# A change to a kernel

A Trainium2 kernel in raw Bass. Each change is traced through the code before it is run; then its result is given, and at the end why.

## The inputs

The reference program's inputs, by name, type and shape:

~~~text
x: float32 [32, 56, 128]
ctx_768: float32 [32, 1500, 96]
g_xattn: float32 [1]
g_ffn: float32 [1]
L0_xattn_Wq: float32 [128, 128]
L0_xattn_bq: float32 [128]
L0_xattn_Wk: float32 [96, 128]
L0_xattn_bk: float32 [128]
L0_xattn_Wv: float32 [96, 128]
L0_xattn_bv: float32 [128]
L0_xattn_Wo: float32 [128, 128]
L0_xattn_bo: float32 [128]
L0_ffn_Wg: float32 [128, 8]
L0_ffn_bg: float32 [8]
L0_ffn_W1: float32 [8, 128, 512]
L0_ffn_b1: float32 [8, 512]
L0_ffn_W2: float32 [8, 512, 128]
L0_ffn_b2: float32 [8, 128]
~~~

## The kernel

This version passes the check below. Parts that the changes do not touch are left out, as marked.

~~~python
from contextlib import ExitStack
import concourse.bass as bass
from concourse import mybir
F32 = mybir.dt.float32
F32R = mybir.dt.float32r
ALU = mybir.AluOpType
ACT = mybir.ActivationFunctionType
AX_X = mybir.AxisListType.X
P = 128
def gated_xattn_moe(nc, x, ctx, g_xattn, g_ffn, Wq, bq, Wk, bk, Wv, bv, Wo, bo,
                    Wg, bg, W1, b1, W2, b2, out):
    B, NQ, D = x.shape
    _, NK, KD = ctx.shape
    HEADS = 16
    HD = D // HEADS
    SCALE = float(HD) ** -0.5
    LN_EPS, GATE_EPS = 1e-5, 1e-12
    KT = 12
    KP = NK // KT
    HQ = HEADS * NQ
    HALF = HQ // 2
    SIDE = P // 2
    CR = KD + 1
    GT = 4
    NG = KT // GT
    CK = GT * KP
    MT = HQ // P
    MN = MT * NG
    PAIRS = HEADS // 2
    PQ = 2 * NQ
    VW = 32
    J, R = 4, 2
    TOK = B * NQ
    TT = TOK // P
    NE, HID = W1.shape[0], W1.shape[2]
    SL = HID // P
# ... lines 37 to 42 stand in the diff
    with ExitStack() as stack:
        def sb(name, shape, dt=F32):
            return stack.enter_context(nc.sbuf_tensor(name, shape, dt))
        def psum(name, shape):
            return stack.enter_context(nc.psum_tensor(name, shape, F32))
        def sem(name):
            return stack.enter_context(nc.semaphore(name))
        x1_dram = nc.dram_tensor("x1_scratch", [TOK, D], F32, kind="Internal").ap()
        scores_ps = psum("scores_ps", [P, 2, 2, 512])
        prep_ps = psum("prep_ps", [P, 2, 512])
        pv_ps = psum("pv_ps", [P, 512])
        misc_ps = psum("misc_ps", [P, 512])
        ident = sb("ident", [P, P])
        head_mask = sb("head_mask", [P, HEADS])
        side_mask = sb("side_mask", [P, HEADS // 2])
        minus_half = sb("minus_half", [NQ, 1])
        ln_eps_c = sb("ln_eps_c", [NQ, 1])
# ... lines 60 to 70 stand in the diff
        bo_b = sb("bo_b", [NQ, D])
        bo_gated = sb("bo_gated", [NQ, D])
        wg = sb("wg", [P, NE])
        wg_h = sb("wg_h", [P, NE], F32R)
# ... lines 75 to 79 left out
        w2 = sb("w2", [P, NU, D])
        b2_r = sb("b2_r", [2 * NE, D])
        b2_h = sb("b2_h", [2 * NE, D], F32R)
        b2_l = sb("b2_l", [2 * NE, D], F32R)
# ... lines 84 to 92 stand in the diff
        q_h = [sb(f"q_h{k}", [P, HEADS, NQ], F32R) for k in range(2)]
        q_lh = [sb(f"q_lh{k}", [P, 2, HEADS // 2, NQ], F32R) for k in range(2)]
        q_full = sb("q_full", [P, NQ])
        q_round = sb("q_round", [P, NQ], F32R)
        q_pair = sb("q_pair", [P, 2, NQ])
        val_all = sb("val_all", [P, 2, KT, PAIRS, VW])
        val = [val_all[0:KP, k] for k in range(2)]
        prob = [sb(f"prob{k}", [KP, HQ]) for k in range(2)]
        x_res = [sb(f"x_res{k}", [NQ, D]) for k in range(2)]
        x_bo = [sb(f"x_bo{k}", [NQ, D]) for k in range(2)]
        x1 = [sb(f"x1_{k}", [NQ, D]) for k in range(2)]
        xn = sb("xn", [NQ, D])
# ... lines 105 to 109 left out
        xn2 = sb("xn2", [NQ, D])
        part_max = sb("part_max", [P, MT, NG])
        neg_max = sb("neg_max", [P, MT])
        acc = sb("acc", [P, R, 2, NQ])
        den_inv = sb("den_inv", [NQ, HEADS])
        heads = sb("heads", [NQ, D])
# ... lines 116 to 135 left out
        early_loaded = sem("early_loaded")
# ... lines 137 to 147 left out
        weights_split = sem("weights_split")
        bo_ready = sem("bo_ready")
        b1_transposed = sem("b1_transposed")
# ... lines 151 to 154 left out
        ln_done = [sem(f"ln{n}_done") for n in (1, 2)]
        xn_transposed = sem("xn_transposed")
        xnT_copied = sem("xnT_copied")
        q_projected = sem("q_projected")
        q_copied = sem("q_copied")
        q_rounded = sem("q_rounded")
        q_split = sem("q_split")
# ... lines 162 to 169 stand in the diff
        k_copied = sem("k_copied")
# ... lines 171 to 179 stand in the diff
        exp_done = sem("exp_done")
        pv_done = sem("pv_done")
        acc_copied = sem("acc_copied")
# ... lines 183 to 192 left out
        x2_l_ready = sem("x2_l_ready")
# ... lines 194 to 223 left out
        def is_first(b):
            return isinstance(b, int) and b == 0
        def uses(b, k):
            return 16 * (b // 2) + 16 if isinstance(b, int) else 8 * (b - k) + 16
        block = stack.enter_context(nc.Block())
        @block.sync
        def _(sp):
            for b in range(2):
                sp.dma_start(x_res[b][:], x[b]).then_inc(x_res_loaded[b], 16)
                sp.dma_start(nat[b][:, :, 0:KD], ctx_v[b]).then_inc(nat_loaded[b], 16)
            def load_ctx(b, k):
# ... lines 235 to 245 stand in the diff
            def load_x(b, k):
                sp.wait_ge(x_bo_ready, b - 1)
                sp.wait_ge(ln_done[0], b - 1)
                sp.dma_start(x_res[k][:], x[b]).then_inc(x_res_loaded[k], 16)
            def main(b, k, ahead, more):
# ... lines 251 to 253 left out
                if ahead >= 1:
                    copy_keys(c, m)
                if not is_first(b):
# ... lines 257 to 264 stand in the diff
            sp.dma_start(w2[:], W2.rearrange("e (s p) d -> p (e s) d", p=P)).then_inc(w_loaded, 16)
            with sp.Fori(0, (B - 4) // 2) as i:
                main(2 * i + 1, 1, 2, True)
# ... lines 268 to 271 left out
            for k in range(2):
                sp.wait_ge(x1_stored[k], 16 * (B // 2))
            sp.dma_start(tok[:], x1_tok).then_inc(x1_loaded, 16)
            for n in range(4):
                sp.wait_ge(y_ready, n + 1)
                tiles = slice(4 * n, min(4 * n + 4, TT))
                sp.dma_start(out_tok[:, tiles], tok[:, tiles]).then_inc(out_stored, 16)
            sp.wait_ge(out_stored, 64)
        @block.gpsimd
        def _(pool):
            nc.gpsimd.memset(ident[:], 0.0).then_inc(blanks_ready, 1)
            for k in range(2):
                nc.gpsimd.memset(nat[k][:, :, KD:CR], 1.0).then_inc(ones_ready, 1)
# ... lines 285 to 294 left out
            nc.gpsimd.affine_select(out=head_mask[:], in_=head_mask[:], compare_op=ALU.is_ge, fill=0.0,
                                    base=0, pattern=[[-HD, HEADS]], channel_multiplier=1).then_inc(consts_ready, 1)
# ... lines 297 to 301 left out
            nc.gpsimd.affine_select(out=head_mask[:], in_=head_mask[:], compare_op=ALU.is_ge, fill=0.0,
                                    base=HD - 1, pattern=[[HD, HEADS]], channel_multiplier=-1).then_inc(consts_ready, 1)
# ... lines 304 to 316 left out
            def diagonals(b, k):
                pool.wait_ge(q_copied, b + 1)
# ... lines 319 to 324 left out
                for n in range(2):
                    last = nc.gpsimd.tensor_tensor(
                        out=q_lh[k][:, n],
                        in0=q_pair[:, n:n + 1, :].to_broadcast([P, HEADS // 2, NQ]),
                        in1=side_mask[:].rearrange("p (h a) -> p h a", a=1).to_broadcast([P, HEADS // 2, NQ]),
                        op=ALU.mult)
                last.then_inc(q_lh_ready, 1)
            def residual_bias(b, k, first):
                pool.wait_ge(x_res_loaded[k], uses(b, k))
                if not first:
                    pool.wait_ge(x1_ready, b - 1)
                    pool.wait_ge(x1_stored[k], uses(b, k) - 16)
                nc.gpsimd.tensor_tensor(out=x_bo[k][:], in0=x_res[k][:], in1=bo_gated[:],
# ... lines 338 to 341 left out
            for n, rows in ((0, slice(SIDE, P)), (1, slice(0, SIDE))):
                for k in range(2):
                    nc.gpsimd.memset(key_h1[k][n][rows].bitcast(F32), 1.0).then_inc(ones_ready, 1)
# ... lines 345 to 347 left out
            pool.wait_ge(ones_ready, 8)
            root(0, 2)
            pool.wait_ge(bo_ready, 1)
# ... lines 351 to 356 stand in the diff
                if ahead >= 1:
                    residual_bias(b + 1, 1 - k, is_first(b))
                if ahead >= 2:
# ... lines 360 to 362 left out
            pool.wait_ge(scored, KT * B)
            pool.wait_ge(w_loaded, 32)
            for e in range(NE):
                nc.gpsimd.tensor_copy(w1_h[:, e], w1[:, e]).then_inc(w1_h_ready, 1)
                pool.wait_ge(w1_h_ready, e + 1)
                nc.gpsimd.tensor_tensor(out=w1_l[:, e], in0=w1[:, e], in1=w1_h[:, e].bitcast(F32),
                                        op=ALU.subtract).then_inc(w1_split, 1)
        @block.scalar
        def _(act):
            H0, H1 = slice(0, SIDE), slice(SIDE, P)
            for dst, src in ((wk_rows[0:KD, :], Wk), (wk_rows[KD:CR, :], row(bk)),
                             (wq[:, 0, :], Wq), (wq[:, 1, H0], Wq[:, H1]), (wq[:, 1, H1], Wq[:, H0]),
                             (bq_c[:, 0:1], column(bq)), (bq_c[H0, 1:2], column(bq)[H1]), (bq_c[H1, 1:2], column(bq)[H0]),
                             (wv_rows[0:KD, :], Wv), (wv_rows[KD:CR, :], row(bv)),
                             (gate_in[:, 0:1], row(g_xattn).to_broadcast([P, 1])),
                             (gate_in[:, 1:2], row(g_ffn).to_broadcast([P, 1])),
                             (bo_b[:], row(bo).to_broadcast([NQ, D]))):
                act.dma_start(dst, src).then_inc(early_loaded, 16)
            for dst, src in ((wo[:], Wo), (wg[:], Wg), (bg_b[:], row(bg).to_broadcast([P, NE])),
# ... lines 382 to 396 stand in the diff
            def copy_xnT(b):
                act.wait_ge(xn_transposed, b + 1)
                nc.scalar.activation(xnT[:], misc_ps[:, 0:NQ], ACT.Copy).then_inc(xnT_copied, 1)
            def copy_q(b):
                act.wait_ge(q_projected, b + 1)
                if not is_first(b):
                    act.wait_ge(q_lh_ready, b)
                nc.scalar.activation(q_pair[:], misc_ps[:, P + NQ:P + 2 * NQ].rearrange("p (a q) -> p a q", a=1)
# ... lines 405 to 415 stand in the diff
                                     misc_ps[0:KP, :].rearrange("k (t p d) -> k t p d", t=GT, d=2 * HD),
                                     ACT.Copy).then_inc(val_copied, 1)
            def finish_acc(b):
                act.wait_ge(pv_done, KT * b + KT)
                nc.scalar.activation(acc[:].rearrange("p r a q -> p (r a q)"), pv_ps[:, 0:R * PQ],
                                     ACT.Copy).then_inc(acc_copied, 1)
            def finish_heads(b):
                act.wait_ge(heads_transposed, b + 1)
                nc.scalar.activation(headsT[:], misc_ps[:, 0:NQ], ACT.Copy).then_inc(headsT_copied, 1)
            def tokens_high(b):
                act.wait_ge(x2_transposed, b + 1)
# ... lines 427 to 450 stand in the diff
                        act.wait_ge(pv_done, KT * b + t - 1)
                    nc.scalar.activation(prob[t % 2][:].rearrange("p (n q) -> p n q", n=2),
                                         scores_ps[0:KP, t % 2, :, 0:HALF], ACT.Exp,
# ... lines 454 to 481 stand in the diff
            tokens_high(B - 1)
            act.wait_ge(gate_step, 3)
            nc.scalar.activation(lexp[:], logit[:], ACT.Exp).then_inc(gate_exp, 1)
            with act.Fori(0, CH) as n:
                for u in range(NU):
# ... lines 487 to 489 left out
                    nc.scalar.activation(gelu[:, u % 3, :], scores_ps[:, (u % 4) // 2, u % 2, 0:HALF], ACT.Gelu,
                                         bias=b1_c[:, u:u + 1]).then_inc(gelu_done, 1)
                act.wait_ge(summed, NU * n + NU)
                nc.scalar.activation(sumT[:, bass.ds(n * HALF, HALF)], pv_ps[:, 0:HALF],
                                     ACT.Copy).then_inc(sum_copied, 1)
        @block.vector
        def _(dve):
            H0, H1 = slice(0, SIDE), slice(SIDE, P)
            def norm_stats(n, src, b):
                nc.vector.bn_stats(stats[n][:], src).then_inc(ln_stats[n], 1)
                dve.wait_ge(ln_stats[n], b + 1)
            def norm_var(n):
                nc.vector.bn_aggr(mean_var[n][:], stats[n][:]).then_inc(ln_var[n], 1)
            def norm_apply(n, dst, src, b):
# ... lines 504 to 522 stand in the diff
                dve.wait_ge(q_rounded, b + 1)
                nc.vector.tensor_tensor(q_pair[H0, 0, :], q_full[H0], q_round[H0].bitcast(F32), ALU.subtract)
                nc.vector.tensor_tensor(q_pair[H1, 1, :], q_full[H1], q_round[H1].bitcast(F32), ALU.subtract
                                        ).then_inc(q_split, 1)
            def reduce_chunk(b, n):
                dve.wait_ge(max_scored, MN * b + n + 1)
                nc.vector.reduce_max(part_max[:, n // NG, n % NG:n % NG + 1], prep_ps[:, n % 2, 0:CK],
                                     AX_X).then_inc(max_reduced, 1)
# ... lines 531 to 541 stand in the diff
                nc.vector.reciprocal(den_inv[:].rearrange("q (n a) -> q n a", a=1),
                                     misc_ps[0:NQ, :].rearrange("q (n w) -> q n w", w=VW)[:, :, 2 * HD:2 * HD + 1]
                                     ).then_inc(den_ready, 1)
# ... lines 545 to 552 left out
            def residual(b, k):
                dve.wait_ge(projected, b + 1)
                dve.wait_ge(x_bo_ready, b + 1)
                nc.vector.scalar_tensor_tensor(out=x1[k][:], in0=misc_ps[0:NQ, 0:D], scalar=gate_tanh[0:NQ, 0:1],
# ... lines 557 to 559 left out
            def tokens_low(b):
                dve.wait_ge(x2_h_ready, b + 1)
                cols = bass.ds(b * NQ, NQ)
                nc.vector.tensor_tensor(x2_l[:, cols], misc_ps[:, 0:NQ], x2_h[:, cols].bitcast(F32), ALU.subtract
                                        ).then_inc(x2_l_ready, 1)
            def load_stats(b, k):
                dve.wait_ge(x_res_loaded[k], uses(b, k))
                norm_stats(0, x_res[k][:], b)
# ... lines 568 to 614 stand in the diff
                        if t == 5:
                            residual(b - 1, m)
                            if ahead == 0:
# ... lines 618 to 644 stand in the diff
            norm_var(1)
            norm_apply(1, xn2[:], x1[1][:], B - 1)
            tokens_low(B - 1)
# ... lines 648 to 655 left out
            step(nc.vector.tensor_tensor(logit[:], misc_ps[:, 0:TT * NE].rearrange("p (t e) -> p t e", e=NE),
# ... lines 657 to 659 left out
            step(nc.vector.tensor_tensor(logit[:], logit[:], over_experts(lmax[:]), ALU.subtract))
# ... lines 661 to 682 left out
            step(nc.vector.tensor_tensor(gate_hl[:, :, NE:2 * NE], gates[:], gate_hl[:, :, 0:NE].bitcast(F32),
                                         ALU.subtract))
            for n in range(4):
                w = min(4, TT - 4 * n) * P
                dve.wait_ge(gates_transposed, n + 1)
                nc.vector.tensor_copy(gT2[:, 512 * n:512 * n + w], prep_ps[0:2 * NE, n % 2, 0:w]
                                      ).then_inc(gates_copied, 1)
            with dve.Fori(0, CH) as n:
                for u in range(NU):
# ... lines 692 to 696 left out
                    nc.vector.tensor_tensor(gated[:, u % 3, :], prep_ps[:, (u // SL) % 2, 0:HALF], gelu[:, u % 3, :],
                                            ALU.mult).then_inc(gated_done, 1)
            dve.wait_ge(x1_loaded, 16)
            for n in range(4):
                dve.wait_ge(y_transposed, n + 1)
                w = min(4, TT - 4 * n)
                tiles = tok[:, 4 * n:4 * n + w, :].rearrange("p t d -> p (t d)")
                nc.vector.scalar_tensor_tensor(out=tiles, in0=scores_ps[:, n // 2, n % 2, 0:w * P],
                                               scalar=gate_tanh[:, 1:2], in1=tiles,
                                               op0=ALU.mult, op1=ALU.add).then_inc(y_ready, 1)
# ... lines 707 to 721 stand in the diff
                last.then_inc(ctx_transposed, 1)
            def transpose_xn(b):
                nc.tensor.transpose(misc_ps[:, 0:NQ], xn[:], ident[0:NQ, 0:NQ]).then_inc(xn_transposed, 1)
            def project_q(b):
                pe.wait_ge(xnT_copied, 1 if is_first(b) else b + 2)
                for n in range(2):
                    last = mm(misc_ps[:, P + n * NQ:P + (n + 1) * NQ], wq[:, n, :], xnT[:], start=True, stop=True)
# ... lines 729 to 755 stand in the diff
                    pe.wait_ge(q_h_ready, b + 1)
                    pe.wait_ge(k_l_ready, NG * b + 2)
                elif n == 1:
                    pe.wait_ge(k_l_ready, NG * b + 3)
                else:
                    pe.wait_ge(max_reduced, MN * b + n - 1)
                g = n % NG
                mm(prep_ps[:, n % 2, 0:CK], q_h[k][:].rearrange("p h q -> p (h q)")[:, n // NG * P:(n // NG + 1) * P],
# ... lines 764 to 782 stand in the diff
                mm(o, key_hl[k][n][:, t, :], q_lh[k][:, n].rearrange("p h q -> p (h q)"), start=True, stop=False)
                last = mm(o, key_h1[k][n][:, t, :],
                          q_h[k][:].rearrange("p h q -> p (h q)")[:, n * HALF:(n + 1) * HALF],
                          start=False, stop=True)
                if n == 1:
                    last.then_inc(scored, 1)
            def value_tile(b, k, t, first):
                pe.wait_ge(exp_done, KT * b + t + 1)
                if t == 0:
                    pe.wait_ge(val_copied, NG * b + NG)
                    if not first:
                        pe.wait_ge(acc_copied, b)
                for r in range(R):
                    for j in range(J):
                        p = J * r + j
                        last = mm(pv_ps[VW * j:VW * j + VW, r * PQ:(r + 1) * PQ], val[k][:, t, p, :],
                                  prob[t % 2][:, p * PQ:(p + 1) * PQ], start=(t == 0 and r == 0), stop=(t == KT - 1),
                                  skip_group_check=True)
                last.then_inc(pv_done, 1)
            def transpose_acc(b):
                for r in range(R):
                    for a in range(2):
                        n = 2 * r + a
                        last = nc.tensor.transpose(misc_ps[0:NQ, n * P:(n + 1) * P], acc[:, r, a, :], ident[:])
                last.then_inc(acc_transposed, 1)
            def transpose_heads(b):
                nc.tensor.transpose(misc_ps[:, 0:NQ], heads[:], ident[0:NQ, 0:NQ]).then_inc(heads_transposed, 1)
            def project(b):
                pe.wait_ge(headsT_copied, b + 1)
                mm(misc_ps[0:NQ, 0:D], headsT[:], wo[:], start=True, stop=True).then_inc(projected, 1)
            def transpose_x2(b):
                nc.tensor.transpose(misc_ps[:, 0:NQ], xn2[:], ident[0:NQ, 0:NQ]).then_inc(x2_transposed, 1)
            pe.wait_ge(consts_ready, 1)
# ... lines 816 to 878 stand in the diff
                        if t == 2:
                            transpose_acc(b - 1)
                        if t == 3:
# ... lines 882 to 902 stand in the diff
            pe.wait_ge(x2_l_ready, B - 1)
            transpose_acc(B - 1)
            pe.wait_ge(heads_ready, B)
            transpose_heads(B - 1)
            project(B - 1)
# ... lines 908 to 914 stand in the diff
                mm(o, x2_h[:, t * P:(t + 1) * P], wg_l[:], start=False, stop=False)
                last = mm(o, x2_l[:, t * P:(t + 1) * P], wg_h[:], start=False, stop=True)
            last.then_inc(logits_done, 1)
            pe.wait_ge(gate_step, GATE_STEPS)
            for n in range(4):
# ... lines 920 to 922 left out
                for t in range(4 * n, 4 * n + w):
                    last = nc.tensor.transpose(prep_ps[0:2 * NE, n % 2, (t % 4) * P:(t % 4 + 1) * P],
                                               gate_hl[:, t, :].bitcast(F32), ident[:])
                last.then_inc(gates_transposed, 1)
# ... lines 927 to 929 left out
            with pe.Fori(0, CH) as n:
                tokens = bass.ds(n * HALF, HALF)
                def hidden(u):
                    e, s = u // SL, u % SL
                    o = scores_ps[:, (u % 4) // 2, u % 2, 0:HALF]
                    wh = w1_h[:, e, s * P:(s + 1) * P]
                    mm(o, wh, x2_h[:, tokens], start=True, stop=False)
                    mm(o, wh, x2_l[:, tokens], start=False, stop=False)
# ... lines 938 to 963 left out
            for n in range(4):
                pe.wait_ge(sum_copied, min(4, (4 * n + 4) * P // HALF + 1))
                w = min(4, TT - 4 * n)
                for t in range(4 * n, 4 * n + w):
                    last = nc.tensor.transpose(scores_ps[:, n // 2, n % 2, (t % 4) * P:(t % 4 + 1) * P],
                                               sumT[:, t * P:(t + 1) * P], ident[:])
                last.then_inc(y_transposed, 1)
# ... lines 971 to 990 left out
~~~

## The check

Each version is built for the chip and then run in the instruction-level simulator with its race detector on. The run must end, and the outputs must be finite and agree with the reference within bounds. A version can fail by a data race, a semaphore race, a deadlock, NaN or inf, wrong values, a read of memory that it has not written, or a refusal by the build. The simulator fills memory that was never written with NaN and refuses most reads of bytes that still belong to an earlier tile.

## Change 1, to the kernel above

~~~diff
--- before.py
+++ after.py
@@ -37,6 +37,7 @@
     NU = NE * SL
     CH = TOK // HALF
     TOP = 2
+    VALUE_STEPS = (0, 5, 6)
     GATE_STEPS = 19
     EARLY_LOADS, LATE_LOADS = 13, 6
     assert KT * KP == NK and MT * P == HQ and TT * P == TOK and CH * HALF == TOK and D == P
@@ -60,11 +61,7 @@
         wq = sb("wq", [P, 2, D])
         bq_c = sb("bq_c", [P, 2])
         wk_rows = sb("wk_rows", [CR, D])
-        wk_h = sb("wk_h", [CR, D], F32R)
-        wk_l = sb("wk_l", [CR, D], F32R)
         wv_rows = sb("wv_rows", [CR, D])
-        wv_h = sb("wv_h", [CR, D], F32R)
-        wv_l = sb("wv_l", [CR, D], F32R)
         wo = sb("wo", [P, D])
         gate_in = sb("gate_in", [P, 2])
         gate_tanh = sb("gate_tanh", [P, 2])
@@ -84,9 +81,10 @@
         lower = sb("lower", [P, NE, NE])
         expert_pick = sb("expert_pick", [2 * NE, NE, P], F32R)
         nat = [sb(f"nat{k}", [KP, KT, CR]) for k in range(2)]
-        ctx_h = sb("ctx_h", [CR, KT, KP], F32R)
-        ctx_l = sb("ctx_l", [CR, KT, KP], F32R)
+        ctxT = sb("ctxT", [CR, KT, KP])
         key_h = sb("key_h", [P, KT, KP], F32R)
+        key_l = sb("key_l", [P, KT, KP], F32R)
+        maxT = sb("maxT", [MT, P], F32R)
         keys = sb("keys", [P, 2, 2, 2, KT, KP], F32R)
         key_hl = [[keys[:, k, 0, n] for n in range(2)] for k in range(2)]
         key_h1 = [[keys[:, k, 1, n] for n in range(2)] for k in range(2)]
@@ -162,8 +160,7 @@
         q_h_ready = sem("q_h_ready")
         q_lh_ready = sem("q_lh_ready")
         ctx_transposed = sem("ctx_transposed")
-        ctx_h_ready = sem("ctx_h_ready")
-        ctx_l_ready = sem("ctx_l_ready")
+        ctx_copied = sem("ctx_copied")
         k_projected = sem("k_projected")
         k_h_ready = sem("k_h_ready")
         k_l_ready = sem("k_l_ready")
@@ -171,9 +168,9 @@
         max_scored = sem("max_scored")
         max_reduced = sem("max_reduced")
         neg_max_ready = sem("neg_max_ready")
-        max_row_done = sem("max_row_done")
-        max_row_half0 = sem("max_row_half0")
-        max_row_half1 = sem("max_row_half1")
+        max_transposed = sem("max_transposed")
+        maxT_ready = sem("maxT_ready")
+        max_placed = sem("max_placed")
         val_done = sem("val_done")
         val_copied = sem("val_copied")
         scored = sem("scored")
@@ -235,11 +232,26 @@
                 sp.wait_ge(ctx_transposed, NG * b - NG)
                 sp.dma_start(nat[k][:, :, 0:KD], ctx_v[b]).then_inc(nat_loaded[k], 16)
             def copy_keys(b, k):
-                sp.wait_ge(k_h_ready, NG * b + NG)
-                for n, rows in ((0, slice(0, SIDE)), (1, slice(SIDE, P))):
-                    sp.dma_start(keys[rows, k, :, n].bitcast(F32),
-                                 key_h[rows].bitcast(F32).rearrange("p (a t) n -> p a t n", a=1)
+                sp.wait_ge(k_l_ready, NG * b + NG)
+                if not (isinstance(b, int) and b < 2):
+                    sp.wait_ge(scored, KT * b - KT)
+                halves = (slice(0, SIDE), slice(SIDE, P))
+                for n in range(2):
+                    sp.dma_start(keys[halves[n], k, :, n].bitcast(F32),
+                                 key_h[halves[n]].bitcast(F32).rearrange("p (a t) n -> p a t n", a=1)
                                  .to_broadcast([SIDE, 2, KT, KP])).then_inc(k_copied, 16)
+                    sp.dma_start(key_hl[k][n][halves[1 - n]].bitcast(F32), key_l[halves[n]].bitcast(F32)
+                                 ).then_inc(k_copied, 16)
+            def place_max(b, k):
+                sp.wait_ge(maxT_ready, b + 1)
+                q = q_h[k][:].bitcast(F32).rearrange("p h q -> p (h q)")
+                m = maxT[:].bitcast(F32)
+                full, rest = divmod(HALF, P)
+                for dst, src in ((q[SIDE:SIDE + 1, 0:full * P], m[0:full, :]),
+                                 (q[SIDE:SIDE + 1, full * P:HALF], m[full:full + 1, 0:rest]),
+                                 (q[0:1, HALF:(full + 1) * P], m[full:full + 1, rest:P]),
+                                 (q[0:1, (full + 1) * P:HQ], m[full + 1:MT, :])):
+                    sp.dma_start(dst, src).then_inc(max_placed, 16)
             def store(b, k):
                 sp.wait_ge(x1_ready, b + 1)
                 sp.dma_start(x1_b[b], x1[k][:]).then_inc(x1_stored[k], 16)
@@ -257,8 +269,11 @@
                     store(b - 1, m)
                 if more:
                     load_x(b + 3, m)
+                if ahead >= 1:
+                    place_max(c, m)
             load_ctx(2, 0)
             copy_keys(0, 0)
+            place_max(0, 0)
             load_x(2, 0)
             main(0, 0, 2, True)
             sp.dma_start(w1[:], W1.rearrange("e d h -> d e h")).then_inc(w_loaded, 16)
@@ -351,6 +366,8 @@
             residual_bias(0, 0, True)
             def main(b, k, ahead):
                 if ahead >= 1:
+                    if not is_first(b):
+                        pool.wait_ge(scored, KT * b)
                     diagonals(b + 1, 1 - k)
                 if not is_first(b):
                     root(1, b)
@@ -382,15 +399,15 @@
                              (b1_rows[:], b1.rearrange("e (s p) -> (e s) p", p=P)),
                              (b2_r[0:NE, :], b2), (b2_r[NE:2 * NE, :], b2)):
                 act.dma_start(dst, src).then_inc(late_loaded, 16)
-            def ctx_high(b, g):
+            def copy_ctx(b, g):
                 act.wait_ge(ctx_transposed, NG * b + g + 1)
-                nc.scalar.activation(ctx_h[:, GT * g:GT * g + GT, :],
+                nc.scalar.activation(ctxT[:, GT * g:GT * g + GT, :],
                                      prep_ps[0:CR, g % 2, 0:CK].rearrange("c (t p) -> c t p", p=KP),
-                                     ACT.Copy).then_inc(ctx_h_ready, 1)
-            def key_high(b, g, first):
+                                     ACT.Copy).then_inc(ctx_copied, 1)
+            def key_high(b, g):
                 act.wait_ge(k_projected, NG * b + g + 1)
-                if g == 0 and not first:
-                    act.wait_ge(k_copied, 32 * b)
+                if g == 0 and not is_first(b):
+                    act.wait_ge(k_copied, 64 * b)
                 src = prep_ps[:, 1 - g % 2, 0:CK].rearrange("c (t p) -> c t p", p=KP)
                 tiles = slice(GT * g, GT * g + GT)
                 nc.scalar.activation(key_h[:, tiles], src, ACT.Copy).then_inc(k_h_ready, 1)
@@ -405,11 +422,9 @@
                                      .to_broadcast([P, 2, NQ]), ACT.Identity, bias=bq_c[:, 1:2])
                 nc.scalar.activation(q_full[:], misc_ps[:, P:P + NQ], ACT.Identity, bias=bq_c[:, 0:1]
                                      ).then_inc(q_copied, 1)
-            def copy_row(b, k):
-                act.wait_ge(max_row_done, b + 1)
-                nc.scalar.activation(q_h[k][SIDE:SIDE + 1, 0:HEADS // 2, :],
-                                     prep_ps[0:1, 0, 0:HALF].rearrange("a (h q) -> a h q", q=NQ),
-                                     ACT.Copy).then_inc(max_row_half0, 1)
+            def copy_max(b):
+                act.wait_ge(max_transposed, b + 1)
+                nc.scalar.activation(maxT[:], misc_ps[0:MT, P:2 * P], ACT.Copy).then_inc(maxT_ready, 1)
             def values(b, k, g):
                 act.wait_ge(val_done, NG * b + g + 1)
                 nc.scalar.activation(val[k][:, GT * g:GT * g + GT, :, 0:2 * HD],
@@ -427,24 +442,28 @@
                 nc.scalar.activation(x2_h[:, bass.ds(b * NQ, NQ)], misc_ps[:, 0:NQ], ACT.Copy
                                      ).then_inc(x2_h_ready, 1)
             copy_xnT(0)
+            copy_ctx(0, 0)
+            copy_ctx(0, 1)
             act.wait_ge(early_loaded, EARLY_LOADS * 16)
-            ctx_high(0, 0)
-            ctx_high(0, 1)
             copy_q(0)
-            ctx_high(0, 2)
+            copy_ctx(0, 2)
             for g in range(NG):
-                key_high(0, g, True)
+                key_high(0, g)
             nc.scalar.activation(gate_tanh[:], gate_in[:], ACT.Tanh).then_inc(tanh_ready, 1)
             for g in range(NG):
                 values(0, 0, g)
             act.wait_ge(b1_transposed, 1)
             nc.scalar.activation(b1_c[:], misc_ps[:, 0:NU], ACT.Copy).then_inc(xnT_copied, 1)
-            copy_row(0, 0)
+            copy_max(0)
             for g in range(NG):
-                ctx_high(1, g)
+                copy_ctx(1, g)
             copy_xnT(1)
+            key_high(1, 0)
+            key_high(1, 1)
+            copy_q(1)
+            key_high(1, 2)
             def main(b, k, ahead):
-                c, m, first = b + 1, 1 - k, is_first(b)
+                c, d, m, first = b + 1, b + 2, 1 - k, is_first(b)
                 for t in range(KT):
                     act.wait_ge(scored, KT * b + t + 1)
                     if not (first and t < 2):
@@ -454,28 +473,28 @@
                                          scale=SCALE).then_inc(exp_done, 1)
                     if t == 0 and not first:
                         finish_acc(b - 1)
-                    if ahead >= 1:
-                        if t == 0:
-                            key_high(c, 0, False)
-                            copy_q(c)
-                            key_high(c, 1, False)
-                        if t == 1:
-                            key_high(c, 2, False)
                     if t == 3 and not first:
                         finish_heads(b - 1)
-                    if ahead >= 1 and 5 <= t <= 7:
-                        values(c, m, t - 5)
-                    if t == 8 and not first:
+                    if ahead >= 1 and t in VALUE_STEPS:
+                        values(c, m, VALUE_STEPS.index(t))
+                    if ahead >= 2:
+                        if t == 8:
+                            copy_ctx(d, 0)
+                            copy_ctx(d, 1)
+                    if ahead >= 1 and t == 8:
+                        copy_max(c)
+                    if ahead >= 2 and t == 9:
+                        copy_ctx(d, 2)
+                    if t == 9 and not first:
                         tokens_high(b - 1)
-                    if ahead >= 1 and t == 9:
-                        copy_row(c, m)
                     if ahead >= 2:
                         if t == 10:
-                            ctx_high(b + 2, 0)
-                            ctx_high(b + 2, 1)
+                            key_high(d, 0)
+                            key_high(d, 1)
+                            copy_xnT(d)
                         if t == 11:
-                            ctx_high(b + 2, 2)
-                            copy_xnT(b + 2)
+                            key_high(d, 2)
+                            copy_q(d)
             batches(act, main)
             finish_acc(B - 1)
             finish_heads(B - 1)
@@ -504,19 +523,11 @@
                 dve.wait_ge(ln_rstd[n], b + 1)
                 nc.vector.tensor_scalar(dst, src, mean_var[n][:, 0:1], rstd[n][:], ALU.subtract, ALU.mult
                                         ).then_inc(ln_done[n], 1)
-            def ctx_low(b, g):
-                dve.wait_ge(ctx_h_ready, NG * b + g + 1)
-                nc.vector.tensor_tensor(ctx_l[:, GT * g:GT * g + GT, :],
-                                        prep_ps[0:CR, g % 2, 0:CK].rearrange("c (t p) -> c t p", p=KP),
-                                        ctx_h[:, GT * g:GT * g + GT, :].bitcast(F32),
-                                        ALU.subtract).then_inc(ctx_l_ready, 1)
-            def key_low(b, k, g):
+            def key_low(b, g):
                 dve.wait_ge(k_h_ready, NG * b + g + 1)
-                src = prep_ps[:, 1 - g % 2, 0:CK].rearrange("c (t p) -> c t p", p=KP)
                 tiles = slice(GT * g, GT * g + GT)
-                nc.vector.tensor_tensor(key_hl[k][0][H1, tiles], src[H0], key_h[H0, tiles].bitcast(F32), ALU.subtract)
-                nc.vector.tensor_tensor(key_hl[k][1][H0, tiles], src[H1], key_h[H1, tiles].bitcast(F32), ALU.subtract
-                                        ).then_inc(k_l_ready, 1)
+                nc.vector.tensor_tensor(key_l[:, tiles], prep_ps[:, 1 - g % 2, 0:CK].rearrange("c (t p) -> c t p", p=KP),
+                                        key_h[:, tiles].bitcast(F32), ALU.subtract).then_inc(k_l_ready, 1)
             def split_q(b):
                 dve.wait_ge(q_copied, b + 1)
                 nc.vector.tensor_copy(q_round[:], q_full[:]).then_inc(q_rounded, 1)
@@ -531,11 +542,6 @@
             def negate_max(b):
                 dve.wait_ge(max_reduced, MN * (b + 1))
                 nc.vector.tensor_reduce(neg_max[:], part_max[:], AX_X, ALU.max, negate=True).then_inc(neg_max_ready, 1)
-            def copy_row(b, k):
-                dve.wait_ge(max_row_done, b + 1)
-                nc.vector.tensor_copy(q_h[k][0:1, HEADS // 2:, :],
-                                      prep_ps[0:1, 1, 0:HALF].rearrange("a (h q) -> a h q", q=NQ)
-                                      ).then_inc(max_row_half1, 1)
             def normalise(b):
                 v = misc_ps[0:NQ, :].rearrange("q (r a j w) -> q r a j w", r=R, a=2, j=J)
                 dve.wait_ge(acc_transposed, b + 1)
@@ -568,47 +574,33 @@
             load_stats(0, 0)
             norm_var(0)
             norm_apply(0, xn[:], x_res[0][:], 0)
-            dve.wait_ge(early_loaded, EARLY_LOADS * 16)
-            for n, (h, v) in enumerate(((wk_h, wk_rows), (wv_h, wv_rows))):
-                nc.vector.tensor_copy(h[:], v[:]).then_inc(weights_split, 1)
-            dve.wait_ge(weights_split, 2)
-            for l, v, h in ((wk_l, wk_rows, wk_h), (wv_l, wv_rows, wv_h)):
-                nc.vector.tensor_tensor(l[:], v[:], h[:].bitcast(F32), ALU.subtract).then_inc(weights_split, 1)
-            ctx_low(0, 0)
-            ctx_low(0, 1)
             split_q(0)
-            ctx_low(0, 2)
             for g in range(NG):
-                key_low(0, 0, g)
+                key_low(0, g)
+            load_stats(1, 1)
+            norm_var(0)
+            norm_apply(0, xn[:], x_res[1][:], 1)
             for n in range(MN):
                 reduce_chunk(0, n)
             negate_max(0)
-            load_stats(1, 1)
-            norm_var(0)
-            norm_apply(0, xn[:], x_res[1][:], 1)
             dve.wait_ge(tanh_ready, 1)
+            dve.wait_ge(early_loaded, EARLY_LOADS * 16)
             nc.vector.tensor_scalar(bo_gated[:], bo_b[:], gate_tanh[0:NQ, 0:1], None, ALU.mult).then_inc(bo_ready, 1)
-            copy_row(0, 0)
-            for g in range(NG):
-                ctx_low(1, g)
+            key_low(1, 0)
+            key_low(1, 1)
+            key_low(1, 2)
+            split_q(1)
             dve.wait_ge(late_loaded, LATE_LOADS * 16)
             nc.vector.tensor_copy(expert_pick[:], sumT[0:2 * NE, 0:NE * P].rearrange("g (e p) -> g e p", e=NE)
                                   ).then_inc(weights_split, 1)
             nc.vector.tensor_copy(wg_h[:], wg[:]).then_inc(weights_split, 1)
             nc.vector.tensor_copy(b2_h[:], b2_r[:]).then_inc(weights_split, 1)
-            dve.wait_ge(weights_split, 7)
+            dve.wait_ge(weights_split, 3)
             nc.vector.tensor_tensor(wg_l[:], wg[:], wg_h[:].bitcast(F32), ALU.subtract).then_inc(weights_split, 1)
             nc.vector.tensor_tensor(b2_l[:], b2_r[:], b2_h[:].bitcast(F32), ALU.subtract).then_inc(weights_split, 1)
             def main(b, k, ahead):
-                c, m, first = b + 1, 1 - k, is_first(b)
+                c, d, m, first = b + 1, b + 2, 1 - k, is_first(b)
                 for t in range(KT):
-                    if ahead >= 1:
-                        if t == 0:
-                            key_low(c, m, 0)
-                            split_q(c)
-                            key_low(c, m, 1)
-                        if t == 1:
-                            key_low(c, m, 2)
                     if not first:
                         if t == 3:
                             normalise(b - 1)
@@ -618,27 +610,27 @@
                                 norm_var(1)
                         if t == 7:
                             norm_apply(1, xn2[:], x1[m][:], b - 1)
-                    if ahead >= 1 and 2 <= t <= 8:
+                    if ahead >= 1 and 1 <= t <= 7:
                         for n in range(NG):
-                            reduce_chunk(c, NG * (t - 2) + n)
+                            reduce_chunk(c, NG * (t - 1) + n)
                             if t == 5 and n == 0 and not first:
                                 norm_var(1)
-                    if ahead >= 1 and t == 8:
+                    if ahead >= 1 and t == 7:
                         negate_max(c)
+                    if ahead >= 2 and t == 8:
+                        load_stats(d, k)
                     if not first and t == 9:
                         tokens_low(b - 1)
-                    if ahead >= 2 and t == 9:
-                        load_stats(b + 2, k)
-                    if ahead >= 1 and t == 9:
-                        copy_row(c, m)
                     if ahead >= 2:
+                        if t == 9:
+                            norm_var(0)
+                            norm_apply(0, xn[:], x_res[k][:], d)
                         if t == 10:
-                            norm_var(0)
-                            ctx_low(b + 2, 0)
-                            norm_apply(0, xn[:], x_res[k][:], b + 2)
-                            ctx_low(b + 2, 1)
+                            key_low(d, 0)
+                            key_low(d, 1)
                         if t == 11:
-                            ctx_low(b + 2, 2)
+                            key_low(d, 2)
+                            split_q(d)
             batches(dve, main)
             normalise(B - 1)
             residual(B - 1, 1)
@@ -707,15 +699,13 @@
         @block.tensor
         def _(pe):
             mm = nc.tensor.matmul
-            def ctx_transpose(b, k, g, first):
+            def ctx_transpose(b, k, g):
                 if g == 0:
                     pe.wait_ge(nat_loaded[k], uses(b, k))
-                    if not first:
-                        pe.wait_ge(max_row_half0, b)
-                if g == 1 and not first:
-                    pe.wait_ge(max_row_half1, b)
+                    if not is_first(b):
+                        pe.wait_ge(max_reduced, MN * b)
                 if g == 2:
-                    pe.wait_ge(ctx_l_ready, NG * b + 1)
+                    pe.wait_ge(ctx_copied, NG * b + 1)
                 for t in range(GT):
                     last = nc.tensor.transpose(prep_ps[0:CR, g % 2, t * KP:(t + 1) * KP],
                                                nat[k][:, GT * g + t, :], ident[0:KP, 0:KP])
@@ -729,27 +719,25 @@
                 last.then_inc(q_projected, 1)
             def project_keys(b, g):
                 if g == 0:
-                    pe.wait_ge(ctx_l_ready, NG * b + 2)
+                    pe.wait_ge(ctx_copied, NG * b + 2)
                 elif g == 1:
-                    pe.wait_ge(ctx_l_ready, NG * b + 3)
+                    pe.wait_ge(ctx_copied, NG * b + 3)
                 else:
                     pe.wait_ge(k_l_ready, NG * b + 1)
-                o = prep_ps[:, 1 - g % 2, 0:CK]
-                high, low = (v[:, GT * g:GT * g + GT, :] for v in (ctx_h, ctx_l))
-                mm(o, wk_h[:], high, start=True, stop=False)
-                mm(o, wk_l[:], high, start=False, stop=False)
-                mm(o, wk_h[:], low, start=False, stop=True).then_inc(k_projected, 1)
-            def make_values(b, g, first):
+                mm(prep_ps[:, 1 - g % 2, 0:CK], wk_rows[:], ctxT[:, GT * g:GT * g + GT, :],
+                   start=True, stop=True).then_inc(k_projected, 1)
+            def make_values(b, g):
                 if g == 0:
-                    if not first:
+                    pe.wait_ge(q_copied, b + 1)
+                elif g == 1:
+                    if not (isinstance(b, int) and b < 2):
                         pe.wait_ge(x1_ready, b - 1)
+                    pe.wait_ge(val_copied, NG * b + g)
                 else:
                     pe.wait_ge(val_copied, NG * b + g)
                 for t in range(GT):
-                    o = misc_ps[0:KP, t * D:(t + 1) * D]
-                    mm(o, ctx_h[:, GT * g + t, :], wv_h[:], start=True, stop=False)
-                    mm(o, ctx_h[:, GT * g + t, :], wv_l[:], start=False, stop=False)
-                    last = mm(o, ctx_l[:, GT * g + t, :], wv_h[:], start=False, stop=True)
+                    last = mm(misc_ps[0:KP, t * D:(t + 1) * D], ctxT[:, GT * g + t, :], wv_rows[:],
+                              start=True, stop=True)
                 last.then_inc(val_done, 1)
             def max_chunk(b, k, n):
                 if n == 0:
@@ -764,19 +752,12 @@
                    key_h[:, GT * g:GT * g + GT, :], start=True, stop=True).then_inc(max_scored, 1)
             def max_row(b):
                 pe.wait_ge(neg_max_ready, b + 1)
-                for j in range(MT):
-                    for lo, hi in (((0, P),) if j != MT // 2 else ((0, SIDE), (SIDE, P))):
-                        half, col = divmod(j * P + lo, HALF)
-                        last = nc.tensor.transpose(prep_ps[0:1, half, col:col + hi - lo],
-                                                   neg_max[lo:hi, j:j + 1], ident[lo:hi, lo:hi])
-                last.then_inc(max_row_done, 1)
+                nc.tensor.transpose(misc_ps[0:MT, P:2 * P], neg_max[:], ident[:]).then_inc(max_transposed, 1)
             def score_half(b, k, t, n, first):
                 if t == 0 and n == 0:
-                    pe.wait_ge(k_copied, 32 * b + 32)
+                    pe.wait_ge(k_copied, 64 * b + 64)
                     pe.wait_ge(q_lh_ready, b + 1)
-                    pe.wait_ge(max_row_half0, b + 1)
-                if t == 0 and n == 1:
-                    pe.wait_ge(max_row_half1, b + 1)
+                    pe.wait_ge(max_placed, 64 * b + 64)
                 if n == 0 and not (first and t < 2):
                     pe.wait_ge(exp_done, KT * b + t - 1)
                 o = scores_ps[0:KP, t % 2, n, 0:HALF]
@@ -816,63 +797,65 @@
             pe.wait_ge(ln_done[0], 1)
             transpose_xn(0)
             pe.wait_ge(ones_ready, 2)
-            ctx_transpose(0, 0, 0, True)
-            ctx_transpose(0, 0, 1, True)
+            ctx_transpose(0, 0, 0)
+            ctx_transpose(0, 0, 1)
             pe.wait_ge(early_loaded, EARLY_LOADS * 16)
             project_q(0)
-            ctx_transpose(0, 0, 2, True)
-            pe.wait_ge(weights_split, 4)
+            ctx_transpose(0, 0, 2)
             for g in range(NG):
                 project_keys(0, g)
-            pe.wait_ge(q_copied, 1)
             for n in range(MN):
                 if n < NG:
-                    make_values(0, n, True)
+                    make_values(0, n)
                 max_chunk(0, 0, n)
             pe.wait_ge(late_loaded, LATE_LOADS * 16)
             pe.wait_ge(val_copied, NG)
             nc.tensor.transpose(misc_ps[:, 0:NU], b1_rows[:], ident[0:NU, 0:NU]).then_inc(b1_transposed, 1)
             max_row(0)
+            for g in range(NG):
+                ctx_transpose(1, 1, g)
+            pe.wait_ge(ln_done[0], 2)
+            pe.wait_ge(maxT_ready, 1)
+            transpose_xn(1)
+            project_keys(1, 0)
+            project_keys(1, 1)
+            project_q(1)
+            project_keys(1, 2)
             pe.wait_ge(ones_ready, 8)
-            for g in range(NG):
-                ctx_transpose(1, 1, g, False)
-                if g == 1:
-                    pe.wait_ge(xnT_copied, 2)
-                    pe.wait_ge(ln_done[0], 2)
-            transpose_xn(1)
             def main(b, k, ahead):
-                c, m, first = b + 1, 1 - k, is_first(b)
+                c, d, m, first = b + 1, b + 2, 1 - k, is_first(b)
                 for t in range(KT):
-                    maxima = ahead >= 1 and 2 <= t <= 8
+                    maxima = ahead >= 1 and 1 <= t <= 7
                     if t == 0 and not first:
                         value_tile(b - 1, m, KT - 1, False)
                     score_half(b, k, t, 0, first)
                     if maxima:
-                        max_chunk(c, m, NG * (t - 2))
+                        max_chunk(c, m, NG * (t - 1))
                     score_half(b, k, t, 1, first)
                     if maxima:
-                        max_chunk(c, m, NG * (t - 2) + 1)
-                    if ahead >= 1 and t == 0:
-                        project_keys(c, 0)
-                        project_q(c)
-                        project_keys(c, 1)
-                    if ahead >= 1 and t == 1:
-                        project_keys(c, 2)
+                        max_chunk(c, m, NG * (t - 1) + 1)
+                    if ahead >= 2 and t == 10:
+                        project_keys(d, 0)
                     if not first:
                         if t == 2:
                             pe.wait_ge(acc_copied, b)
                             if ahead >= 1:
-                                pe.wait_ge(q_copied, c + 1)
+                                pe.wait_ge(val_copied, NG * c + 1)
                         if t == 3:
                             pe.wait_ge(heads_ready, b)
-                        if t == 8:
+                        if t == 9:
                             pe.wait_ge(ln_done[1], b)
                             if ahead >= 1:
-                                pe.wait_ge(val_copied, NG * c + NG)
-                        if t == 11:
+                                pe.wait_ge(maxT_ready, c + 1)
+                    if ahead >= 1 and t == 8:
+                        pe.wait_ge(val_copied, NG * c + NG)
+                        pe.wait_ge(neg_max_ready, c + 1)
+                    if ahead >= 2 and t == 10:
+                        pe.wait_ge(ln_done[0], d + 1)
+                        if first:
+                            pe.wait_ge(maxT_ready, c + 1)
+                        else:
                             pe.wait_ge(x2_l_ready, b)
-                    if ahead >= 2 and t == 11:
-                        pe.wait_ge(ln_done[0], b + 3)
                     if t >= 1:
                         value_tile(b, k, t - 1, first)
                     if not first:
@@ -882,21 +865,26 @@
                             transpose_heads(b - 1)
                         if t == 4:
                             project(b - 1)
-                        if t == 8:
+                        if t == 9:
                             transpose_x2(b - 1)
-                    if ahead >= 1 and 5 <= t <= 7:
-                        make_values(c, t - 5, first)
+                    if ahead >= 1 and t in VALUE_STEPS:
+                        make_values(c, VALUE_STEPS.index(t))
                     if maxima:
-                        max_chunk(c, m, NG * (t - 2) + 2)
-                    if ahead >= 1 and t == 9:
+                        max_chunk(c, m, NG * (t - 1) + 2)
+                    if ahead >= 1 and t == 8:
                         max_row(c)
                     if ahead >= 2:
+                        if t == 8:
+                            ctx_transpose(d, k, 0)
+                            ctx_transpose(d, k, 1)
+                        if t == 9:
+                            ctx_transpose(d, k, 2)
                         if t == 10:
-                            ctx_transpose(b + 2, k, 0, False)
-                            ctx_transpose(b + 2, k, 1, False)
+                            transpose_xn(d)
+                            project_keys(d, 1)
                         if t == 11:
-                            ctx_transpose(b + 2, k, 2, False)
-                            transpose_xn(b + 2)
+                            project_q(d)
+                            project_keys(d, 2)
             batches(pe, main)
             value_tile(B - 1, 1, KT - 1, False)
             pe.wait_ge(acc_copied, B)
@@ -908,7 +896,7 @@
             pe.wait_ge(ln_done[1], B)
             transpose_x2(B - 1)
             pe.wait_ge(x2_l_ready, B)
-            pe.wait_ge(weights_split, 9)
+            pe.wait_ge(weights_split, 5)
             for t in range(TT):
                 o = misc_ps[:, t * NE:(t + 1) * NE]
                 mm(o, x2_h[:, t * P:(t + 1) * P], wg_h[:], start=True, stop=False)
~~~

### Trace

1. Hunks in order.
- Constants: VALUE_STEPS added.
- Buffers: wk_h/l, wv_h/l, ctx_h/l go; ctxT, key_l, maxT come.
- Semaphores: ctx_copied, max_transposed, maxT_ready, max_placed replace the ctx_h/ctx_l and max_row ones.
- SP: copy_keys issues four DMAs; place_max is new; main and prologue call it.
- Pool: `scored` wait before diagonals.
- ACT: copy_ctx, key_high, copy_max; prologue and step schedule moved one batch ahead (d = b+2).
- DVE: key_low writes key_l; weight splits dropped; schedule moved.
- PE: fp32 projections from wk_rows/wv_rows, a single max transpose into misc_ps[0:MT, P:2P], score waits, moved schedule, threshold 5 for weights_split.

2. Sizes. Chunks cover t=1..7 with three each, so MN=21, MT=7, HQ=896, HALF=448, NQ=56. `divmod(HALF, P)` gives full=3, rest=64. place_max sends 384 elements from maxT rows 0:3, then 64, then 64, then 384 from rows 4:7. Sum 896, and row j column p is query j*128+p, the order of the transpose of neg_max. A [1,384] destination faces a [3,128] source: equal counts, different shapes. The Trainium skill does not say whether the builder takes this; it stays a small build risk.

3. Do the key copies address the right bytes? key_hl[k][0][H1] takes key_l[H0] and key_hl[k][1][H0] takes key_l[H1], the same map as the old subtractions. Each of four DMAs adds 16, so batch b ends at 64b+64, matching `pe.wait_ge(k_copied, 64 * b + 64)`. Could the next batch's increments meet that wait? copy_keys(1) needs k_l_ready 6, which needs key_high(1), which waits k_copied 64. Counts cannot mix.

4. Reuse of key_h and key_l. key_high(d, 0) waits k_copied 64d, so the copies of d-1 have landed; key_low(d) follows k_h_ready. max_chunk(d-1) reads of key_h finish before k_projected(d, 0) on PE, whose matmuls complete in program order. The slot in `keys` is protected by `sp.wait_ge(scored, KT * b - KT)`: for b=2 that is 12, batch 0 done. For b=0 and 1 the slots are fresh.

5. q_h. diagonals(b+1) could overwrite the slot that scores of b-1 read. `pool.wait_ge(scored, KT * b)` orders it. For b=0, slot 1 is fresh. place_max(c) follows maxT_ready, hence negate_max, hence every max_chunk read of q_h. maxT is rewritten only after max_transposed(c), which PE issues after waiting max_placed 64b+64. Ordered.

6. prep_ps. ctx_transpose(d, 0) and (d, 1) wait max_reduced 21d, all chunks of d-1. Group 2 waits ctx_copied 3d+1 (bank 0 read out). project_keys(d, 0) on bank 1 waits 3d+2; g=1 on bank 0 waits 3d+3; g=2 waits k_l_ready 3d+1. max_chunk 0 and 1 wait 3d+2 and 3d+3. Each bank has its reader waited for. ctxT is rewritten after ctx_transposed(d), which is later on PE than make_values(c, 2) at t=6.

7. Prologue. DVE waited for x_res 1 and normalises it earlier; xn reuse needs transpose_xn(0) finished, and split_q(0) already waited q_copied from the later project_q(0). PE waits ln_done[0] 2 and maxT_ready 1 before transpose_xn(1); ACT's copy_max(0) precedes its copy_ctx(1). weights_split counts: three copies give 3, two subtracts give 5. Those agree. project_q(1) waits xnT_copied 3: xn(0), b1, xn(1). No cycle appears.

8. Middle trip in misc_ps, b=5, c=6, d=7, ahead=2. t=0 make_values(6, 0) waits q_copied 7. t=2 waits val_copied 19 before transpose_acc(4). t=3 heads_ready 5, t=4 project. t=5 make_values(6, 1) waits x1_ready 5, the residual's read. t=8 waits val_copied 21, max_row. t=9 waits maxT_ready 7, transpose_x2(4). t=10 waits x2_l_ready 5, then transpose_xn(7). Every reader is covered. In b=0 the wait is maxT_ready 2.

9. Cross-engine order at t=8..11: ACT takes copy_ctx(d, 0), (d, 1), copy_max(c); PE issues max_row(c) first, then the transposes, none waiting for a later ACT item. PE's t=10 wait on ln_done[0] d+1 needs DVE's t=9 norm_apply, behind tokens_low(b-1), behind ACT's tokens_high at t=9 and PE's transpose_x2 at t=9. No deadlock.

10. Last trips. What happens at b=B-2, ahead=1? At t=9 PE issues transpose_x2(B-3) into misc_ps[:, 0:NQ]. ACT reads it in tokens_high(B-3), DVE in tokens_low(B-3): `nc.vector.tensor_tensor(x2_l[:, cols], misc_ps[:, 0:NQ], ...)`, adding to x2_l_ready. Before the change, PE at t=11 took `pe.wait_ge(x2_l_ready, b)` under `if not first`, whatever ahead was. The new one stands inside `if ahead >= 2 and t == 10:`. At ahead=1 it is absent.

11. What is the next PE write to misc_ps? In main(B-1), ahead=0, t=0 has no make_values. At t=2 PE waits `acc_copied` B-1; the val_copied wait needs ahead >= 1. Then transpose_acc(B-2) writes misc_ps[0:NQ, 0:512], over the same bank and partitions 0:56 that tokens_low(B-3) reads.

12. Does any indirect chain carry that DVE read to PE? acc_copied comes from ACT's finish_acc, behind tokens_high on ACT only; ACT waits in between are scored and pv_done, from PE. score_half waits: exp_done (ACT); k_copied from copy_keys(B-1), gated by k_l_ready and scored; q_lh_ready B from diagonals(B-1), issued at the start of Pool's main(B-2); max_placed from negate_max at DVE t=7, before tokens_low at t=9. SP's store(B-3) waits for the residual at DVE t=5. heads_ready comes after the t=2 write. `pe.wait_ge(x2_l_ready, B - 1)` stands after the whole of main(B-1). No edge follows tokens_low(B-3). The PSUM page asks for semaphore guarding by bank and quadrant, and queue order on PE says nothing about DVE.

13. Weighing. The steady state is fully ordered. The tail has an unordered DVE read against a PE write in misc_ps. Timing would normally place the read much earlier, so values would likely be right, but the detector works on order. The batches call for ahead=1 is left out, yet the `ahead` tests for 2, 1 and 0 imply it. The DMA shape difference is the lesser risk and would be met earlier if real. The forecast is a data race.

Verdict before the run: it fails with a data race (chance of passing: 14 in 100).

### Result

The version failed with a data race.

~~~text
PsumBankConflict: PSUM bank conflict (core 0): PE WRITE(misc_ps) and the earlier Activation READ(misc_ps) both use PSUM bank 7, partitions 0-31, and nothing orders them: the earlier instruction is Activation instruction #33 and engine PE is only synchronized with Activation instructions through #32.
Prior Instruction I-474 : ACT Activation wait:S[b1_transposed]>=1 out=[dt.float32@b1_c_set:[[32, 128], [1, 32]]] in=[dt.float32@misc_ps_set:[[512, 128], [1, 32]], 0, 1, 0] func=ActivationFunctionType.Copy  update:S[xnT_copied]++1
Current Instruction I-2133 :  PE Matmult wait:S[neg_max_ready]>=1 out=[dt.float32@misc_ps_set+128:[[512, 7], [1, 128]]] in=[dt.float32@ident_set:[[128, 128], [1, 128]], dt.float32@neg_max_set:[[7, 128], [1, 7]]] start_tensor_calc=True stop_tensor_calc=True is_transpose=True tile_size=(128, 32) tile_position=(0, 0)  update:S[max_transposed]++1
~~~

## Trying a fix

Activation instruction #33 is the `b1_c` copy: it reads `misc_ps` columns 0:32 after `b1_transposed`. The PE write I-2133, output `misc_ps_set+128` over 7 partitions, is the transpose in `max_row(0)`. Both use bank 7, partitions 0-31. PE waits `val_copied` NG before the `b1_rows` transpose, then only `neg_max_ready`, so its knowledge of Activation ends at #32. The change set this off by moving `max_row` from `prep_ps` to `misc_ps`; the prologue's dropped `pe.wait_ge(xnT_copied, 2)` stood after `max_row(0)`. PE must see that count before `max_row(0)`; later is too late. The same slip, a missing reader wait on `misc_ps`, stands in the ahead=1 batch of steps 10 to 12: `x2_l_ready` is waited for only under `ahead >= 2`. That wait is restored.

~~~diff
--- before.py
+++ after.py
@@ -812,4 +812,5 @@
             pe.wait_ge(val_copied, NG)
             nc.tensor.transpose(misc_ps[:, 0:NU], b1_rows[:], ident[0:NU, 0:NU]).then_inc(b1_transposed, 1)
+            pe.wait_ge(xnT_copied, 2)
             max_row(0)
             for g in range(NG):
@@ -851,4 +852,6 @@
                         pe.wait_ge(val_copied, NG * c + NG)
                         pe.wait_ge(neg_max_ready, c + 1)
+                    if ahead == 1 and t == 10:
+                        pe.wait_ge(x2_l_ready, b)
                     if ahead >= 2 and t == 10:
                         pe.wait_ge(ln_done[0], d + 1)
~~~

`copy_xnT(0)` and the `b1_c` copy give `xnT_copied` 2 before `copy_max(0)`, so the first wait orders the reported read and can be met. In the ahead=1 batch `tokens_low(b - 1)` runs at t=9 and needs nothing from PE past t=9, so the second wait adds no cycle. A left-out line or another missing edge behind the first stop remains the risk; the other bank, slot and count handoffs recount cleanly, so a pass is likely. Chance of passing: 80 in 100.

The patched version passed the check.

The run confirms that the patched program is race-free under the check; it was not run on a chip. The patch cures both faults and keeps the whole change. Neither hunk ran alone, so the `x2_l_ready` hunk is not proven separately, and that an ahead=1 batch exists rests on the left-out `batches`. The wait could also stand before `transpose_acc` at t=2 of the last batch.

## Why change 1 failed

The PSUM page decides a conflict by bank and quadrant, not by address: disjoint columns of one bank still conflict. Before the change, no `misc_ps` write followed the b1 copy until `transpose_xn(1)`, behind the deleted wait. A chip is exposed too: by that page an overlap of a TensorE write and a ScalarE read there raises `PSUM_COLLISION` and can corrupt the read. Whether they overlap in time was not run.

The trace in hindsight. Right outcome, wrong cause: steps 10 to 12 decided it with the tail pair, DVE's `tokens_low(B-3)` read against `transpose_acc(B-2)`. The reported pair is in the prologue. Step 7 checked that `maxT_ready` 1 stands "before transpose_xn(1)" but never tested the earlier `max_row(0)` against ACT's b1 read, though it counted b1 among the `xnT_copied` increments.

The tail fault agrees with the printed code; it was not run on its own. The patched version removes it: `pe.wait_ge(x2_l_ready, b)` at t=10 gives B-2 at b=B-2, covering batch B-3. Steps 10 and 13 rested on the left-out `batches`. Step 2's doubt about DMA shapes is settled: the program was built and ran.

To carry over. When a PE output moves to another PSUM tile, list at every call, prologue and last batch included, each engine's last read of that bank and quadrant, even at other columns, and find the PE wait that covers it.
